# A change to a kernel

A Trainium2 kernel in raw Bass. Each change is traced through the code before it is run; then its result is given, and at the end why.

## The inputs

From the reference program:

~~~python
kernel_name = 'mk_prb_d2_jaxref_r8_40acb0'
~~~

The reference program's inputs, by name, type and shape:

~~~text
L0_attn_x: float32 [4, 512, 128]
L0_attn_W_disp: float32 [128, 256]
L0_attn_W_val: float32 [128, 128]
L0_attn_rel_pos_emb: float32 [64, 16]
L0_attn_W_strain: float32 [16, 16]
L0_attn_W_pos: float32 [16, 16]
L0_attn_W_bond: float32 [16, 1]
L0_attn_W_dmg: float32 [16, 16]
L0_attn_b_dmg: float32 [16]
L0_attn_W_dmg_out: float32 [16, 1]
L0_attn_b_dmg_out: float32 [1]
L0_attn_W_cproj: float32 [128, 128]
L0_ffn_scale: float32 [128]
L0_ffn_gate_w: float32 [16, 128]
L0_ffn_gate_b: float32 [16]
L0_ffn_mlp1_w: float32 [16, 256, 128]
L0_ffn_mlp1_b: float32 [16, 256]
L0_ffn_mlp2_w: float32 [16, 128, 128]
L0_ffn_mlp2_b: float32 [16, 128]
L1_attn_w_qkv: float32 [128, 384]
L1_attn_w_out: float32 [128, 128]
L1_ffn_rw1: float32 [128, 512]
L1_ffn_rb1: float32 [512]
L1_ffn_rw2: float32 [512, 8]
L1_ffn_rb2: float32 [8]
L1_ffn_W1: float32 [8, 128, 512]
L1_ffn_b1: float32 [8, 512]
L1_ffn_W2: float32 [8, 512, 128]
L1_ffn_b2: float32 [8, 128]
~~~

## The kernel

This version passes the check below. Parts that the changes do not touch are left out, as marked.

~~~python
from contextlib import ExitStack
import concourse.bass as bass
from concourse import mybir
F32 = mybir.dt.float32
F32R = mybir.dt.float32r
I32 = mybir.dt.int32
U32 = mybir.dt.uint32
BF16 = mybir.dt.bfloat16
ALU = mybir.AluOpType
ACT = mybir.ActivationFunctionType
AX = mybir.AxisListType
P = 128
B, T, C = 4, 512, 128
NT = T // P
TT = B * NT
H0, BD, HS = 16, 16, 8
WIN = 64
G = 2
HG = H0 // G
# ... lines 20 to 33 left out
ROWS = 4 * GROUPS * P
# ... lines 35 to 47 left out
        self.sem, self.n = sem, 0
    def inc(self, instruction, by=1):
# ... lines 50 to 71 left out
        def sem(name):
            return ctx.enter_context(nc.semaphore(name))
# ... lines 74 to 89 left out
def top_k_route(v, link, scores, route, m8, gt, eq, c0, c1, small, n_exp, k, exp_ready, exp_done):
# ... lines 91 to 98 left out
    v.tensor_reduce(small[:, 0, :], gt[:], AX.X, ALU.add)
    src, dst = eq, c0
    step = 1
    while step < n_exp:
        v.tensor_copy(dst[:, :, 0:step], src[:, :, 0:step])
        link(v.tensor_tensor(dst[:, :, step:], src[:, :, step:], src[:, :, :n_exp - step], ALU.add))
        src, dst = dst, (c1 if dst is c0 else c0)
        step *= 2
    link(v.tensor_scalar(small[:, 1, :], small[:, 0, :], -1.0, float(k), ALU.mult, ALU.add))
    need = small[:, 1, :].unsqueeze(2).to_broadcast(full)
    link(v.tensor_tensor(dst[:], src[:], need, ALU.is_le))
    link(v.tensor_tensor(dst[:], dst[:], eq[:], ALU.mult))
    link(v.tensor_tensor(gt[:], gt[:], dst[:], ALU.add))
    v.tensor_tensor(route[:], scores[:], m8[:, :, 0:1].to_broadcast(full), ALU.subtract).then_inc(exp_ready, 1)
    v.wait_ge(exp_done, 1)
    link(v.tensor_tensor(route[:], route[:], gt[:], ALU.mult))
    link(v.tensor_reduce(small[:, 0, :], route[:], AX.X, ALU.add))
    link(v.reciprocal(small[:, 1, :], small[:, 0, :]))
    return v.tensor_tensor(route[:], route[:], small[:, 1, :].unsqueeze(2).to_broadcast(full), ALU.mult)
def first_layer(nc, t_in, l0, sb, psum, sem, ident, ACC, nhalf, stats, mv, rstd, carried):
# ... lines 119 to 138 left out
        sem(n) for n in ("ad_pe", "ad_sb", "d_parts", "part1", "rest1", "part2", "part3", "ds_zero"))
# ... lines 140 to 143 left out
    with ExitStack() as su:
# ... lines 145 to 154 left out
        wblk = sb("wblk", [P, 2, HG, BD], F32, su)
        rel = sb("rel", [WIN, BD], F32, su)
        relT = sb("relT", [BD, WIN], F32, su)
        wpos = sb("wpos", [BD, HG, BD], F32, su)
# ... lines 159 to 163 left out
        mask8 = sb("mask8", [P, HG], F32, su)
        ones8 = sb("ones8", [P, HG], F32, su)
# ... lines 166 to 176 left out
        S = [psum(f"su{i}", [P, 512], su) for i in range(8)]
# ... lines 178 to 188 left out
        def _(sp):
# ... lines 190 to 192 left out
            with nc.allow_non_contiguous_dma(reason="small weights"):
                sp.dma_start(wdisp[:], wd.rearrange("k (g n) -> k g n", g=G)).then_inc(d_attn_w, 16)
                for s, n in enumerate(("L0_attn_W_strain", "L0_attn_W_dmg")):
                    sp.dma_start(wrep[:, s, :], dram_rows(t_in[n], 0, [[0, HG], [BD, BD], [1, BD]])).then_inc(d_attn_w, 16)
                for s, n in enumerate(("L0_attn_W_bond", "L0_attn_W_dmg_out")):
                    sp.dma_start(wcol[:, s:s + 1], dram_rows(t_in[n], 0, [[0, HG], [1, BD], [1, 1]])).then_inc(d_attn_w, 16)
                sp.dma_start(bdmg[:], dram_rows(t_in["L0_attn_b_dmg"], 0, [[0, HG], [1, BD], [1, 1]])).then_inc(d_attn_w, 16)
                sp.dma_start(bdo[:], dram_rows(t_in["L0_attn_b_dmg_out"], 0, [[0, P], [1, 1]])).then_inc(d_attn_w, 16)
                sp.dma_start(rel[:], t_in["L0_attn_rel_pos_emb"]).then_inc(d_attn_w, 16)
                sp.dma_start(wpos[:], dram_rows(t_in["L0_attn_W_pos"], 0, [[BD, BD], [0, HG], [1, BD]])).then_inc(d_attn_w, 16)
# ... lines 203 to 224 left out
        def _(pool):
# ... lines 226 to 231 left out
            link(pool.affine_select(out=mask8[:], in_=ones8[:], compare_op=ALU.is_ge, fill=0.0, base=0,
                                    pattern=[[-BD, HG]], channel_multiplier=1))
            pool.affine_select(out=mask8[:], in_=mask8[:], compare_op=ALU.is_ge, fill=0.0, base=BD - 1,
                               pattern=[[BD, HG]], channel_multiplier=-1).then_inc(const_ready, 1)
            pool.wait_ge(mv_ready, 1)
            link(pool.tensor_scalar(rstd[:], mv[:, :, 1], EPS, 1.0, ALU.add, ALU.mult))
# ... lines 238 to 246 left out
            link(pool.tensor_scalar(r2[:], ss[:], 1.0 / C, EPS, ALU.mult, ALU.add))
# ... lines 248 to 257 left out
        def _(v):
# ... lines 259 to 268 left out
            for t in range(TT):
                last = v.tensor_scalar(XN[:, t, :], X[:, t, :], mv[:, t, 0:1], rstd[:, t:t + 1], ALU.subtract, ALU.mult)
            last.then_inc(xn_ready, 1)
            v.wait_ge(xn_ready, 1)
            for t in range(TT):
                last = v.tensor_tensor_reduce(TF[:, t, :], XN[:, t, :], XN[:, t, :], 1.0, 0.0, ALU.mult, ALU.add,
# ... lines 275 to 278 left out
            for s in range(2):
                v.tensor_tensor(wblk[:, s, :, :], wrep[:, s, :].unsqueeze(1).to_broadcast([P, HG, BD]),
                                mask8[:].unsqueeze(2).to_broadcast([P, HG, BD]), ALU.mult)
            link(v.memset(lred[:], 0.0))
            for s in range(2):
                for a in range(4):
                    last = v.tensor_scalar(lred[:, s, a, a:32:4], mask8[:], wcol[:, s:s + 1], None, ALU.mult)
            for n in range(3):
                v.tensor_copy(eyes[32 * n:32 * n + 32, 0, :], ident[32 * n:32 * n + 32, 32 * n:32 * n + 32])
                v.tensor_scalar(eyes[32 * n:32 * n + 32, 1, :], ident[32 * n:32 * n + 32, 32 * n:32 * n + 32], -1.0, None, ALU.mult)
            v.tensor_scalar(bdo[:], bdo[:], 0.5, None, ALU.mult).then_inc(blk_ready, 1)
            v.wait_ge(r2_ready, 1)
            for t in range(TT):
                last = v.tensor_scalar(TF[:, t, :], XN[:, t, :], r2[:, t:t + 1], None, ALU.mult)
# ... lines 293 to 300 left out
            v.tensor_tensor(ACC[:], X[:], XN[:], ALU.add)
            v.wait_ge(sT_pe, 1)
            link(v.tensor_tensor(gsc[:].rearrange("p (b i) e -> p b i e", b=B),
                                 S[0][:, :].rearrange("p (i b e) -> p b i e", i=NT, b=B)[:, :, :, 0:E0],
                                 gb[:].unsqueeze(1).unsqueeze(1).to_broadcast([P, B, NT, E0]), ALU.add))
# ... lines 306 to 325 left out
                act.wait_ge(mlp_pe, i + 1)
                dst, e = (w1T, 4 * i) if i < 4 else (w2T, 4 * i - 16)
                act.activation(dst[:, e:e + 4, :].rearrange("p e c -> p (e c)"), S[6 + i % 2][:, :], ACT.Copy,
                               scale=1.0 if i < 4 else (LIMIT + 1.0) / 2).then_inc(mlp_sb, 1)
            act.wait_ge(exp_ready, 1)
            act.activation(route[:], route[:], ACT.Exp).then_inc(exp_done, 1)
            for i in range(4, 8):
                act.wait_ge(mlp_pe, i + 1)
                dst, e = (w1T, 4 * i) if i < 4 else (w2T, 4 * i - 16)
                act.activation(dst[:, e:e + 4, :].rearrange("p e c -> p (e c)"), S[6 + i % 2][:, :], ACT.Copy,
                               scale=1.0 if i < 4 else (LIMIT + 1.0) / 2).then_inc(mlp_sb, 1)
            for i in range(4):
                act.wait_ge(mzt_pe, i + 1)
                act.copy(mz[:, 4 * i:4 * i + 4, :].rearrange("p q t -> p (q t)"), S[6 + i % 2][:, 0:256]).then_inc(mzt_sb, 1)
        @block.tensor
        def _(pe):
            pe.wait_ge(const_ready, 1)
            pe.wait_ge(d_attn_w, 16 * 12)
            for g in range(G):
                last = pe.transpose(S[6][:, P * g:P * g + P], wdisp[:, g, :], ident[:])
            last.then_inc(wt_pe, 1)
            pe.wait_ge(wt_sb, 1)
            pe.wait_ge(blk_ready, 1)
            for g in range(G):
                for s in range(2):
                    at = P * (2 * g + s)
                    last = pe.matmul(S[7][:, at:at + P], wdispT[:, g, :], wblk[:, s, :, :].rearrange("p h c -> p (h c)"),
                                     start=True, stop=True)
            last.then_inc(wad_pe, 1)
            pe.wait_ge(d_gate_w, 64)
            pe.transpose(S[0][:, 0:E0], gw[:], ident[0:E0, 0:E0])
            pe.transpose(S[0][0:BD, 64:64 + WIN], rel[:], ident[0:WIN, 0:WIN])
            pe.transpose(S[0][:, 128:128 + E0], b1r[:, 0:2 * I0:2], ident[0:E0, 0:E0]).then_inc(misc_pe, 1)
            pe.wait_ge(xn_ready, 1)
            for b in range(B):
                for i in range(NT):
                    last = pe.transpose(S[2 + b][:, P * i:P * i + P], XN[:, NT * b + i, :], ident[:])
                last.then_inc(xnT_pe, 1)
            pe.wait_ge(misc_sb, 1)
            pe.matmul(S[0][:, 256:256 + WIN], wpos[:].rearrange("k h c -> k (h c)"), relT[:], start=True, stop=True).then_inc(misc_pe, 1)
            pe.wait_ge(tf_ready, 1)
            for b in range(B):
                pe.wait_ge(xnT_sb, b + 1)
                for i in range(NT):
                    last = pe.transpose(S[2 + b][:, P * i:P * i + P], TF[:, NT * b + i, :], ident[:])
                last.then_inc(tT_pe, 1)
            pe.wait_ge(misc_sb, 1)
            pe.wait_ge(tT_sb, B)
            for b in range(B):
                last = pe.matmul(S[1][32 * b:32 * b + 32, :], gwT[:], tT[:, b, :], start=True, stop=True)
            last.then_inc(gate_pe, 1)
            pe.wait_ge(wad_sb, 1)
            for i in range(8):
                if i == 2:
                    pe.wait_ge(gT_sb, 1)
                    pe.wait_ge(misc_sb, 2)
                    for n in range(NT):
                        last = pe.transpose(S[0][:, P * n:P * n + P], gscT[:, P * n:P * n + P], ident[:])
                    last.then_inc(sT_pe, 1)
                if i >= 4:
                    pe.wait_ge(ad_sb, i - 3)
                pe.matmul(S[2 + i % 4][:, :], wad[:, 0, i // 4, :], xnT[:, i % 4, PAD:PAD + T], start=True, stop=True).then_inc(ad_pe, 1)
            pe.wait_ge(d_mlp_w, 48)
            for i in range(8):
                if i >= 2:
                    pe.wait_ge(mlp_sb, i - 1)
                src, e = (w1r, 4 * i) if i < 4 else (w2r, 4 * i - 16)
                for n in range(4):
                    last = pe.transpose(S[6 + i % 2][:, P * n:P * n + P], src[:, e + n, :], ident[:])
                last.then_inc(mlp_pe, 1)
            pe.wait_ge(mt_ready, 1)
            pe.wait_ge(mlp_sb, 8)
            for i in range(4):
                if i >= 2:
                    pe.wait_ge(mzt_sb, i - 1)
                for n in range(4):
                    last = pe.transpose(S[6 + i % 2][:, WIN * n:WIN * n + WIN],
                                        mt2[:, 4 * i + n, :, :].rearrange("t n j -> t (n j)"), ident[0:WIN, 0:WIN])
                last.then_inc(mzt_pe, 1)
    items_reduced, banks_free = sem("items_reduced"), sem("banks_free")
# ... lines 406 to 412 stand in the diff
    band_pe, band_act, band_dve, vw_pe, vw_sb, nd_pe, rc_ready, att_ready = (
        sem(n) for n in ("band_pe", "band_act", "band_dve", "vw_pe", "vw_sb", "nd_pe", "rc_ready", "att_ready"))
    vp_zero, side_pe, side_sb = sem("vp_zero"), sem("side_pe"), sem("side_sb")
    for g in range(G):
        with ExitStack() as lp:
            ring = sb(f"ring{g}", [P, RING, 2, B, T], F32, lp)
            xg = sb(f"xg{g}", [P, 2, T], F32, lp)
            t2 = sb(f"t2{g}", [P, 2, T], F32, lp)
            w1s = sb(f"w1s{g}", [P, I0], F32, lp)
            DS = sb(f"DS{g}", [P, 4, B, TP], BF16, lp)
            rest = ring[:, RING - 1, 0]
            halves = ring[:, RING - 1, 1].bitcast(BF16)
            parts = (halves[:, :, 0:T], halves[:, :, T:2 * T], xg[:].bitcast(BF16).rearrange("p c (h t) -> p (c h) t", h=2))
            LG = psum(f"LG{g}", [P, 2, 2, T], lp)
            SD = psum(f"SD{g}", [P, 2, T], lp)
            PH = psum(f"PH{g}", [P, T], lp)
            PY = psum(f"PY{g}", [P, 4, C], lp)
            block = lp.enter_context(nc.Block())
            N0 = g * WIN
            Q0 = g * JQ
            U0 = g * 32
            @block.sync
            def _(sp):
                sp.wait_ge(ds_zero, g + 1)
                for n, ready in enumerate((part1, part2, part3)):
                    sp.wait_ge(ready, g + 1)
                    for q in range(4):
                        sp.dma_start(DS[32 * n:32 * n + 32, q, :, PAD:PAD + T], parts[n][32 * q:32 * q + 32]).then_inc(d_parts, 16)
            @block.gpsimd
            def _(pool):
                pool.memset(DS[0:96, :, :, 0:PAD], 0.0)
                pool.memset(DS[0:96, :, :, PAD + T:TP], 0.0).then_inc(ds_zero, 1)
                if g == 0:
                    pool.sem_inc(items_reduced, RING)
                    pool.sem_inc(banks_free, 2)
                    pool.sem_inc(y_used, 1)
                    pool.sem_inc(xg_ready, 1)
                def stage(it):
                    pool.tensor_copy(w1s[:], w1T[:, bass.ds(HG * g + it, 1), :]).then_inc(w1_staged, 1)
# ... lines 452 to 460 stand in the diff
                    slot, t0 = n % RING, first_step(j)
                    extra = bdmg[:, 0:1] if s else PT[:, j:j + 1]
                    return v.scalar_tensor_tensor(out=ring[:, slot, s, :, t0:T], in0=AD[:, s, :, j + t0:j + T],
                                                  scalar=extra, in1=AD[:, s, :, PAD + t0:PAD + T],
                                                  op0=ALU.add, op1=ALU.subtract)
                def item(n, j):
                    v.wait_ge(items_reduced, N0 + j + 1)
                    ins = strain(n, j, 0)
                    if n not in pe_items(j // 8):
                        ins = strain(n, j, 1)
                    ins.then_inc(strain_ready, 1)
                def logits(par, q):
                    v.wait_ge(th_ready, Q0 + q + 1)
                    t0 = first_step(4 * q)
                    zq = Z[:, q, t0:T]
                    v.scalar_tensor_tensor(out=zq, in0=zq, scalar=-5.0, in1=LG[:, par, 0, t0:T], op0=ALU.mult, op1=ALU.add
                                           ).then_inc(banks_free, 1)
                def glu_in(c, it, u):
# ... lines 479 to 488 stand in the diff
                        a = ACC[:, 4 * c + i, :]
                        ins = v.scalar_tensor_tensor(out=a, in0=PY[:, i, :], scalar=route[:, 4 * c + i, HG * g + it:HG * g + it + 1],
                                                     in1=a, op0=ALU.mult, op1=ALU.add)
                    ins.then_inc(y_used, 1)
# ... lines 493 to 522 stand in the diff
                v.tensor_tensor(rest, AD[:, 1, :, PAD:PAD + T], parts[0], ALU.subtract).then_inc(rest1, 1)
                strain(0, 0, 1).then_inc(strain_ready, 1)
                v.wait_ge(part2, g + 1)
                v.tensor_tensor(parts[2], rest, parts[1], ALU.subtract).then_inc(part3, 1)
                item(1, 1)
                item(2, 2)
                v.wait_ge(d_parts, 192 * (g + 1))
                glu_in(0, 0, U0)
# ... lines 531 to 536 stand in the diff
                    j, slot = 8 * it + n, n % RING
                    t0 = first_step(j)
                    act.wait_ge(strain_ready, N0 + j + 1)
                    if n not in pe_items(it):
                        tiles = ring[:, slot, :, :, t0:T]
                        act.activation(tiles, tiles, ACT.Gelu).then_inc(gelu_done, 1)
                        return
                    f = 2 * pe_item(g, it, n)
                    tiles = ring[:, slot, 0, :, t0:T]
                    act.wait_ge(sd_ready, f + 1)
                    act.activation(ring[:, slot, 1, 0:2, t0:T], SD[:, :, t0:T], ACT.Gelu, bias=bdmg[:, 0:1]).then_inc(sd_taken, 1)
                    if between:
                        between()
                    act.activation(tiles, tiles, ACT.Gelu)
                    act.wait_ge(sd_ready, f + 2)
                    act.activation(ring[:, slot, 1, 2:4, t0:T], SD[:, :, t0:T], ACT.Gelu, bias=bdmg[:, 0:1]).then_inc(gelu_done, 1)
                def tanh(par, q):
                    act.wait_ge(items_reduced, RING + N0 + 4 * q + 4)
                    t0 = first_step(4 * q)
                    act.activation(Z[:, q, t0:T], LG[:, par, 1, t0:T], ACT.Tanh,
                                   bias=bdo[:, 0:1], scale=0.5).then_inc(th_ready, 1)
                def sig(c, u):
                    act.wait_ge(xg_ready, u + 2)
# ... lines 560 to 585 stand in the diff
            def _(pe):
                def reduce(n, j, q):
                    slot, par, t0 = n % RING, (n // 4) % 2, first_step(j)
                    if n % 4 == 0:
                        pe.wait_ge(banks_free, Q0 + q + 1)
                    pe.wait_ge(gelu_done, N0 + j + 1)
                    for s in range(2):
                        for b in range(B):
                            mm = pe.matmul(LG[32 * b:32 * b + 32, par, s, t0:T], lred[:, s, n % 4, :], ring[:, slot, s, b, t0:T],
                                           start=(n % 4 == 0), stop=(n % 4 == 3))
                    mm.then_inc(items_reduced, 1)
                def strain(n, it, half):
                    if n not in pe_items(it):
                        return
                    j = 8 * it + n
                    t0 = first_step(j)
                    if half:
                        pe.wait_ge(sd_taken, pe_item(g, it, n) + 1)
                    elif n != pe_items(it)[0]:
                        pe.wait_ge(gelu_done, N0 + 8 * it + pe_items(it)[pe_items(it).index(n) - 1] + 1)
                    elif it:
                        pe.wait_ge(gelu_done, N0 + 8 * it - 8 + PE_ITEMS[-1] + 1)
                    if n == FIRST_PE_ITEMS[0] and it == 0 and half == 0:
                        pe.wait_ge(d_parts, 192 * (g + 1))
                    for sign, at in ((0, j + t0), (1, PAD + t0)):
                        for i in range(2):
                            for q in range(4):
                                mm = pe.matmul(SD[32 * q:32 * q + 32, i, t0:T], eyes[0:96, sign, :], DS[0:96, q, 2 * half + i, at:at + T - t0],
                                               start=(sign == 0), stop=(sign == 1))
                    mm.then_inc(sd_ready, 1)
                def hidden(c, u, staged):
                    pe.wait_ge(w1_staged, staged)
                    pe.wait_ge(xg_ready, u + 1)
                    pe.matmul(PH[:], w1s[:], tT[:, c, :], start=True, stop=True).then_inc(h_ready, 1)
                def expert_out(c, it, u):
                    pe.wait_ge(s_ready, u + 1)
                    pe.wait_ge(y_used, u + 1)
                    for i in range(4):
                        mm = pe.matmul(PY[:, i, :], xg[:, c % 2, P * i:P * i + P], w2T[:, bass.ds(HG * g + it, 1), :].rearrange("p o c -> p (o c)"),
                                       start=True, stop=True)
                    mm.then_inc(y_ready, 1)
# ... lines 627 to 664 stand in the diff
            zs = sb(f"zs{g}", [P, 2, NG, WIN, 4], F32, sm)
            if g == G - 1:
                rtT = sb("rtT", [E0, NT, P], F32, sm)
            wide = sb(f"wide{g}", [P, 2, NG, P, 4], F32, sm)
            wtT = sb(f"wtT{g}", [P, 32, P], F32, sm)
            mx = sb(f"mx{g}", [P, 2, 32], F32, sm)
            rc = sb(f"rc{g}", [P, 2, P], F32, sm)
            ZT = psum(f"ZT{g}", [P, JQ, P], sm)
            WB = psum(f"WB{g}", [P, 4, 4, P], sm)
            block = sm.enter_context(nc.Block())
            M0 = NT * g
            WF = WB[:].rearrange("p a n t -> p (a n) t")
            banks = (WB[:, 0], WB[:, 1], ZT[:, 0:4, :], ZT[:, 4:8, :])
            VW = ZT[:, 12:16, :].rearrange("p a c -> p (a c)")
            def scored(k):
                return WF if k % 2 else ZT[:]
            def turned(i):
                return banks[i % 4]
            def summed(k):
                return ZT[:, 8:12, :] if k % 2 else WB[:, 3]
            @block.gpsimd
            def _(pool):
                pool.memset(vp[:], 0.0).then_inc(vp_zero, 1)
                def read(k):
                    pool.wait_ge(d_out[k], 16 * (g + 1))
                    if k >= 2:
                        pool.wait_ge(band_pe, 8 * (M0 + k - 1))
                    for h in range(2):
                        rows = dram_rows(band, (k * 2 + h) * 64 * 32 * P, [[32 * P - 4, 64], [1, 32 * P]])
                        pool.dma_start(wide[64 * h:64 * h + 64, k % 2].rearrange("r g s n -> r (g s n)"), rows).then_inc(d_in[k], 16)
                for k in range(NT):
                    read(k)
            @block.sync
            def _(sp):
                def write(k):
                    sp.wait_ge(ex_ready, M0 + k + 1)
                    sp.dma_start(band[k].rearrange("p (g r) -> p g r", g=NG)[:, :, 0:4 * WIN],
                                 zs[:, k % 2].rearrange("p g s n -> p g (s n)")).then_inc(d_out[k], 16)
                for k in range(NT):
                    write(k)
            @block.vector
            def _(v):
                zh = Z[:, :, 0:WIN]
                v.tensor_tensor(zh, zh, mz[:], ALU.add).then_inc(zm_ready, 1)
                def weigh(k):
                    m, par = M0 + k, k % 2
                    v.wait_ge(zt_ready, m + 1)
                    if k >= 1:
                        v.wait_ge(ex_ready, m)
                    zt = scored(k).rearrange("p q (n j) -> p n q j", j=4)
                    v.tensor_reduce(mx[:, par], zt, AX.XY, ALU.max).then_inc(mx_ready, 1)
                    v.wait_ge(mx_ready, m + 1)
                    v.tensor_tensor(zd[:], zt, mx[:, par].unsqueeze(2).unsqueeze(3).to_broadcast([P, 32, JQ, 4]),
                                    ALU.subtract).then_inc(zs_ready, 1)
                def turn(k):
                    for i in range(1, 8, 2):
                        v.wait_ge(band_pe, 8 * (M0 + k) + i + 1)
                        v.tensor_copy(wtT[:, 4 * i:4 * i + 4, :], turned(i)).then_inc(band_dve, 1)
                def divide(k):
                    m, ti = M0 + k, ORDER[k]
                    v.wait_ge(nd_pe, m + 1)
                    v.reciprocal(rc[:], summed(k)[:, 0:2, :]).then_inc(rc_ready, 1)
                    v.wait_ge(rc_ready, m + 1)
                    v.tensor_tensor(attT[:, g, :, P * ti:P * ti + P], summed(k)[:, 2:4, :], rc[:], ALU.mult).then_inc(att_ready, 1)
                def bias(i):
                    v.wait_ge(side_pe, 2 * i + 2)
                    a = ACC[:, NT * i:NT * i + NT, :]
                    v.tensor_tensor(a, a, WB[:, 2], ALU.add).then_inc(side_sb, 1)
                for k in range(NT):
                    weigh(k)
                for k in range(NT):
                    turn(k)
                    divide(k)
                    if g == G - 1:
                        bias(k)
            @block.scalar
            def _(act):
                def weigh(k):
                    act.wait_ge(zs_ready, M0 + k + 1)
                    if k >= 2:
# ... lines 745 to 754 left out
                def values(k):
# ... lines 756 to 759 left out
                    for hh in range(4):
                        ins = act.copy(vp[:, par, :, hh:HG:4, 8 * hh:8 * hh + 8],
                                       VW.rearrange("p (n h e) -> p n h e", n=8, e=HS)[:, :, hh:HG:4, :])
# ... lines 763 to 780 left out
            def _(pe):
# ... lines 782 to 822 left out
                def gather(k):
# ... lines 824 to 830 left out
                    for bb in range(2):
                        for hh in range(4):
                            for t4 in range(4):
                                b, qd = 2 * bb + t4 // 2, t4 % 2
                                n = HG * b + 4 * qd + hh
                                pe.matmul(acc[32 * t4:32 * t4 + 32, bb, :], lones[:, hh, :], wtT[:, n, :],
                                          start=(hh == 0), stop=(hh == 3))
                    for bb in range(2):
                        for h in range(2):
                            for hh in range(4):
                                for t4 in range(4):
                                    b, qd = 2 * bb + t4 // 2, t4 % 2
                                    n = HG * b + 4 * qd + hh
# ... lines 844 to 859 left out
def second_layer(nc, t_in, out, l1, sb, psum, sem, ident, ACC, nhalf, stats, mv, rstd, carried):
# ... lines 861 to 889 left out
    gates = sb("gates", [P, K1, TT], F32, l1)
# ... lines 891 to 898 left out
    with ExitStack() as su:
# ... lines 900 to 914 left out
        S = [psum(f"sv{i}", [P, 512], su) for i in range(8)]
# ... lines 916 to 940 left out
        def _(pool):
# ... lines 942 to 949 left out
            for b in range(B):
                r = slice(NT * b, NT * b + NT)
                pool.wait_ge(mv_ready, b + 1)
                link(pool.tensor_scalar(rstd[:, r], mv[:, r, 1], EPS, 1.0, ALU.add, ALU.mult))
# ... lines 954 to 960 left out
            def pick(out_ap, in_ap, op, base, pattern, mult, fill):
                return pool.affine_select(out=out_ap, in_=in_ap, compare_op=op, fill=fill, base=base, pattern=pattern,
                                          channel_multiplier=mult)
# ... lines 964 to 966 left out
            def rows(lo, hi, dst):
# ... lines 968 to 970 left out
                link(pool.tensor_tensor(picked[:, 1, 0:2], picked[:, 0, 0:2], picked[:, 0, 2:4], ALU.add))
                link(pool.tensor_tensor(dst, picked[:, 1, 0:1], picked[:, 1, 1:2], ALU.add))
            rows(16, 23, neglo[:, 0:1])
            rows(8, 15, neglo[:, 1:2])
            link(pool.tensor_scalar(neglo[:], neglo[:], -1.0, 1.0, ALU.mult, ALU.mult))
            rows(24, 25, onesrow[:, 0:1])
            link(pool.tensor_tensor(neglo[:, 1:2], neglo[:, 1:2], onesrow[:], ALU.add))
# ... lines 978 to 985 left out
        def _(v):
            link = chain_of(v, s_dve)
            def normalised(b):
                v.wait_ge(rstd_ready, b + 1)
                for t in range(NT * b, NT * b + NT):
                    last = v.tensor_scalar(XN[:, t, :], ACC[:, t, :], mv[:, t, 0:1], rstd[:, t:t + 1], ALU.subtract, ALU.mult)
                last.then_inc(xn_ready, 1)
            for b in range(B):
                v.wait_ge(cp_pe, b + 1)
                a = ACC[:, NT * b:NT * b + NT, :]
                link(v.tensor_tensor(a, a, S[4 + b][:, :].rearrange("p (i c) -> p i c", i=NT), ALU.add))
# ... lines 997 to 1009 left out
            link(v.tensor_tensor(sc[:].rearrange("p (b i) e -> p b i e", b=B),
                                 S[0][:, :].rearrange("p (i b e) -> p b i e", i=NT, b=B)[:, :, :, 0:E1],
                                 rb2[:].unsqueeze(1).unsqueeze(1).to_broadcast([P, B, NT, E1]), ALU.add))
# ... lines 1013 to 1016 left out
            for i in range(4):
                v.wait_ge(b2_pe, i + 1)
                a = ACC[:, 4 * i:4 * i + 4, :].rearrange("p t c -> p (t c)")
                v.tensor_tensor(a, a, S[2 + i % 2][:, :], ALU.add).then_inc(b2_sb, 1)
# ... lines 1021 to 1110 left out
    def back_of(stage):
        names = []
        for Q in range(HQ * (stage - 1), HQ * stage):
# ... lines 1114 to 1434 left out
    def _(v):
        link = chain_of(v, s_disp)
        def dispatch():
# ... lines 1438 to 1443 left out
            for n in range(4):
                dst = cum[:, n % 2]
                v.tensor_copy(dst[:, 0:step, :], src[:, 0:step, :])
                link(v.tensor_tensor(dst[:, step:, :], src[:, step:, :], src[:, :TT - step, :], ALU.add))
# ... lines 1448 to 1450 left out
            link(v.scalar_tensor_tensor(out=above[:], in0=tick[:, 0:TT].unsqueeze(1).to_broadcast([P, E1, TT]), scalar=float(P),
                                        in1=total.unsqueeze(2).to_broadcast([P, E1, TT]), op0=ALU.mult, op1=ALU.is_lt))
            v.tensor_tensor(rank[:], cum[:, 0], before, ALU.add)
            link(v.tensor_reduce(held[:, 0, :], above[:], AX.X, ALU.add))
            src, step = held[:, 0], 1
            for n in range(3):
                dst = ends[:, n % 2]
                v.tensor_copy(dst[:, 0:step], src[:, 0:step])
                link(v.tensor_tensor(dst[:, step:], src[:, step:], src[:, :E1 - step], ALU.add))
                src, step = dst, 2 * step
            last = ends[:, 0, :]
            tiles = ROWS // P
            v.tensor_tensor(owner[:], last.unsqueeze(1).to_broadcast([P, tiles, E1]), tick[:].unsqueeze(2).to_broadcast([P, tiles, E1]), ALU.is_le)
            link(v.tensor_tensor(held[:, 1, :], last, held[:, 0, :], ALU.subtract))
            v.tensor_reduce(ownerf[:], owner[:], AX.X, ALU.add)
            link(v.scalar_tensor_tensor(out=rank[:], in0=held[:, 1, :].unsqueeze(1).to_broadcast(full), scalar=float(P), in1=rank[:],
                                        op0=ALU.mult, op1=ALU.add))
            v.tensor_scalar(owneri[:], ownerf[:], float(E1 - 1), None, ALU.min).then_inc(table_ready, 1)
            src, step = gt, 1
            for n in range(3):
                dst = pick1[:, n % 2]
                v.tensor_copy(dst[:, :, 0:step], src[:, :, 0:step])
                link(v.tensor_tensor(dst[:, :, step:], src[:, :, step:], src[:, :, :E1 - step], ALU.add))
                src, step = dst, 2 * step
            for k in range(K1):
                link(v.scalar_tensor_tensor(out=pick1[:, 1], in0=pick1[:, 0], scalar=float(k + 1), in1=gt[:], op0=ALU.is_equal, op1=ALU.mult))
                v.tensor_tensor(cum[:, 0], pick1[:, 1], rank[:], ALU.mult)
                link(v.tensor_tensor(cum[:, 1], pick1[:, 1], gate[:], ALU.mult))
                v.tensor_reduce(slotf[:, k, :], cum[:, 0], AX.X, ALU.add)
                link(v.tensor_reduce(gates[:, k, :], cum[:, 1], AX.X, ALU.add))
            v.tensor_copy(sloti[:], slotf[:]).then_inc(slots_ready, 1)
        def low_part(b, name):
# ... lines 1483 to 1485 left out
            v.scalar_tensor_tensor(out=dst[:, b % 2, 2 * i:2 * i + 2, :], in0=hi[slot],
                                   scalar=neglo[:, 0:1] if name[0] == "q" else neglo[:, 1:2],
                                   in1=SS[:, slot, :, :], op0=ALU.mult, op1=ALU.add).then_inc(freed[slot], 1)
# ... lines 1489 to 1493 left out
        def negative_maxima(b):
# ... lines 1495 to 1498 left out
            v.tensor_scalar(nx[:, :, :, 24].bitcast(F32R), m, -1.0, None, ALU.mult).then_inc(nx_hi, 1)
            v.wait_ge(nx_hi, b + 1)
            v.scalar_tensor_tensor(out=nx[:, :, :, 25], in0=m, scalar=-1.0, in1=nx[:, :, :, 24], op0=ALU.mult,
                                   op1=ALU.subtract).then_inc(nx_ready, 1)
        def add_maxima(b, name):
# ... lines 1504 to 1506 left out
            v.tensor_tensor(part_q, part_q.bitcast(F32), SS[:, slot, :, :], ALU.add).then_inc(freed[slot], 1)
# ... lines 1508 to 1525 left out
        def normalise(Q, so_far):
            q = Q % HQ
            v.wait_ge(inverted, so_far)
            v.tensor_tensor(AT[:, q, :], ND[:, q % 2, :], AT[:, q, :], ALU.mult).then_inc(at_ready, 1)
        def normalise_last(b, name):
            q, slot = int(name[1]), slot_of(b, name)
            filled_by(v, b, name)
            for i in range(NT):
# ... lines 1534 to 1536 left out
                v.tensor_tensor(cols, ND[:, q % 2, P * i:P * i + P], cols, ALU.mult).then_inc(last_ready, 1)
        def add_last(b):
            slot = slot_of(b, "o")
            for half in range(2):
                v.wait_ge(last_out, half + 1)
                a = ACC[:, NT * b + 2 * half:NT * b + 2 * half + 2, :].rearrange("p t c -> p (t c)")
                v.tensor_tensor(a, a, SS[:, slot, half, 0:2 * P], ALU.add).then_inc(combined, 1)
        def add_out(b):
# ... lines 1545 to 1547 left out
            v.tensor_tensor(a, a, SS[:, slot, 0, :], ALU.add).then_inc(freed[slot], 1)
        def combine(b):
            v.wait_ge(d_gather[b], 16 * NT * K1)
            if b < B - 1:
                emptied(v, b, "o")
            for k in range(K1):
                if k:
                    link(ins)
                for t in range(NT * b, NT * b + NT):
                    a = ACC[:, t, :]
                    ins = v.scalar_tensor_tensor(out=a, in0=yg[k][:, t, :], scalar=gates[:, k, t:t + 1], in1=a, op0=ALU.mult, op1=ALU.add)
            if b < B - 1:
                ins.then_inc(combined, 1)
            else:
                link(ins)
        for s in range(STAGES):
            for n in range(steps[s]):
# ... lines 1565 to 1576 left out
                if n < len(backs[s]):
# ... lines 1578 to 1588 left out
                    else:
# ... lines 1590 to 1596 left out
                        if b == B - 1 and int(name[1]) % 2 and i == 5 and Q % HQ >= 1:
                            combine(Q % HQ - 1)
                        if Q == NQ - 1 and i == 3:
                            combine(B - 1)
# ... lines 1601 to 1615 left out
~~~

## The check

Each version is built for the chip and then run in the instruction-level simulator with its race detector on. The run must end, and the outputs must be finite and agree with the reference within bounds. A version can fail by a data race, a semaphore race, a deadlock, NaN or inf, wrong values, a read of memory that it has not written, or a refusal by the build. The simulator fills memory that was never written with NaN and refuses most reads of bytes that still belong to an earlier tile.

## Change 1, to the kernel above

~~~diff
--- before.py
+++ after.py
@@ -406,7 +406,7 @@
     strain_ready, gelu_done, th_ready = sem("strain_ready"), sem("gelu_done"), sem("th_ready")
     w1_staged, h_ready, xg_ready, sig_ready, s_ready, y_ready, y_used = (
         sem(n) for n in ("w1_staged", "h_ready", "xg_ready", "sig_ready", "s_ready", "y_ready", "y_used"))
-    sd_ready, sd_taken = sem("sd_ready"), sem("sd_taken")
+    sd_ready, sd_taken, one_added = sem("sd_ready"), sem("sd_taken"), sem("one_added")
     zm_ready, zt_ready, mx_ready, zs_ready, ex_ready = (sem(n) for n in ("zm_ready", "zt_ready", "mx_ready", "zs_ready", "ex_ready"))
     d_out = [sem(f"d_skew{k}") for k in range(NT)]
     d_in = [sem(f"d_band_in{k}") for k in range(NT)]
@@ -452,9 +452,20 @@
                 stage(0)
                 for q in range(JQ - 1):
                     pool.memset(Z[:, q, 0:first_step(4 * q)], 0.0)
-                for it in range(7):
-                    pool.wait_ge(h_ready, U0 + 4 * it + 4)
-                    stage(it + 1)
+                def glu_out(c, u):
+                    pool.wait_ge(sig_ready, u + 1)
+                    pool.tensor_scalar(t2[:, c % 2, :], t2[:, c % 2, :], 1.0, 1.0, ALU.add, ALU.mult).then_inc(one_added, 1)
+                    pool.wait_ge(one_added, u + 1)
+                    pool.tensor_tensor(xg[:, c % 2, :], t2[:, c % 2, :], xg[:, c % 2, :], ALU.mult).then_inc(s_ready, 1)
+                for it in range(8):
+                    u = U0 + 4 * it
+                    glu_out(0, u)
+                    glu_out(1, u + 1)
+                    if it < 7:
+                        pool.wait_ge(h_ready, u + 4)
+                        stage(it + 1)
+                    glu_out(2, u + 2)
+                    glu_out(3, u + 3)
             @block.vector
             def _(v):
                 def strain(n, j, s):
@@ -479,10 +490,6 @@
                     v.wait_ge(h_ready, u + 1)
                     v.tensor_scalar(xg[:, c % 2, :], PH[:], b1T[:, HG * g + it:HG * g + it + 1], LIMIT,
                                     ALU.add, ALU.min).then_inc(xg_ready, 1)
-                def glu_out(c, u):
-                    v.wait_ge(sig_ready, u + 1)
-                    v.scalar_tensor_tensor(out=xg[:, c % 2, :], in0=t2[:, c % 2, :], scalar=1.0, in1=xg[:, c % 2, :],
-                                           op0=ALU.add, op1=ALU.mult).then_inc(s_ready, 1)
                 def combine(c, it, u):
                     v.wait_ge(y_ready, u + 1)
                     for i in range(4):
@@ -493,30 +500,28 @@
                 def body(it):
                     j, u, more = 8 * it, U0 + 4 * it, it < 7
                     item(3, j + 3)
-                    glu_out(0, u)
-                    item(4, j + 4)
-                    glu_in(1, it, u + 1)
                     if it:
                         logits(1, 2 * it - 1)
+                    item(4, j + 4)
+                    if it:
+                        combine(3, it - 1, u - 1)
+                    glu_in(1, it, u + 1)
+                    item(5, j + 5)
+                    item(6, j + 6)
                     combine(0, it, u)
-                    item(5, j + 5)
                     glu_in(2, it, u + 2)
-                    item(6, j + 6)
-                    glu_out(1, u + 1)
-                    glu_out(2, u + 2)
                     item(7, j + 7)
                     combine(1, it, u + 1)
                     glu_in(3, it, u + 3)
                     if more:
                         item(0, j + 8)
+                        item(1, j + 9)
                     logits(0, 2 * it)
-                    glu_out(3, u + 3)
+                    if more:
+                        item(2, j + 10)
                     combine(2, it, u + 2)
                     if more:
-                        item(1, j + 9)
                         glu_in(0, it + 1, u + 4)
-                        item(2, j + 10)
-                    combine(3, it, u + 3)
                 v.wait_ge(items_reduced, N0 + 1)
                 strain(0, 0, 0)
                 v.wait_ge(part1, g + 1)
@@ -531,6 +536,7 @@
                 for it in range(8):
                     body(it)
                 logits(1, 15)
+                combine(3, 7, U0 + 31)
             @block.scalar
             def _(act):
                 def gelu(n, it, between=None):
@@ -560,26 +566,26 @@
                     act.activation(t2[:, c % 2, :], xg[:, c % 2, :], ACT.Tanh, scale=ALPHA / 2).then_inc(sig_ready, 1)
                 def body(it):
                     u = U0 + 4 * it
+                    sig(0, u)
                     gelu(2, it)
                     gelu(3, it)
                     gelu(4, it)
                     sig(1, u + 1)
-                    sig(2, u + 2)
                     gelu(5, it)
                     gelu(6, it)
+                    sig(2, u + 2)
                     tanh(0, 2 * it)
                     sig(3, u + 3)
                     gelu(7, it)
                     if it < 7:
                         gelu(0, it + 1)
-                        gelu(1, it + 1, lambda: sig(0, u + 4))
+                        gelu(1, it + 1)
                     tanh(1, 2 * it + 1)
                 act.copy(parts[0], AD[:, 1, :, PAD:PAD + T]).then_inc(part1, 1)
                 act.wait_ge(rest1, g + 1)
                 act.copy(parts[1], rest).then_inc(part2, 1)
                 gelu(0, 0)
                 gelu(1, 0)
-                sig(0, U0)
                 for it in range(8):
                     body(it)
             @block.tensor
@@ -627,38 +633,37 @@
                 def body(it):
                     j, u, w, more = 8 * it, U0 + 4 * it, HG * g + it + 1, it < 7
                     strain(1, it, 1)
+                    if it:
+                        expert_out(3, it - 1, u - 1)
+                    strain(2, it, 0)
                     reduce(0, j, 2 * it)
-                    strain(2, it, 0)
+                    strain(2, it, 1)
                     reduce(1, j + 1, 2 * it)
-                    strain(2, it, 1)
-                    expert_out(0, it, u)
+                    hidden(1, u + 1, w)
+                    strain(4, it, 0)
                     reduce(2, j + 2, 2 * it)
-                    strain(4, it, 0)
-                    hidden(2, u + 2, w)
                     strain(4, it, 1)
                     reduce(3, j + 3, 2 * it)
+                    expert_out(0, it, u)
+                    hidden(2, u + 2, w)
                     strain(6, it, 0)
                     reduce(4, j + 4, 2 * it + 1)
                     expert_out(1, it, u + 1)
+                    strain(6, it, 1)
                     hidden(3, u + 3, w)
-                    strain(6, it, 1)
+                    strain(7, it, 0)
                     reduce(5, j + 5, 2 * it + 1)
-                    strain(7, it, 0)
+                    strain(7, it, 1)
+                    reduce(6, j + 6, 2 * it + 1)
                     expert_out(2, it, u + 2)
                     if more:
+                        strain(1, it + 1, 0)
                         hidden(0, u + 4, w + 1)
-                    strain(7, it, 1)
-                    reduce(6, j + 6, 2 * it + 1)
-                    if more:
-                        strain(1, it + 1, 0)
-                    expert_out(3, it, u + 3)
                     reduce(7, j + 7, 2 * it + 1)
-                    if more:
-                        hidden(1, u + 5, w + 1)
                 hidden(0, U0, HG * g + 1)
-                hidden(1, U0 + 1, HG * g + 1)
                 for it in range(8):
                     body(it)
+                expert_out(3, 7, U0 + 31)
         with ExitStack() as sm:
             vp = sb(f"vp{g}", [P, 2, 8, HG, 32], F32, sm)
             zd = sb(f"zd{g}", [P, 32, JQ, 4], F32, sm)
~~~

### Trace

**Step 1. Hunks in order.**
- Semaphores: adds `one_added`.
- Pool: `glu_out` moves here as two instructions on `t2[:, c % 2]` and `xg[:, c % 2]`. `stage(it + 1)` now sits between `glu_out(1)` and `glu_out(2)`.
- DVE: `glu_out` is removed. `item`, `logits`, `combine` and `glu_in` are reordered. `combine(3)` slips into the next body, with a tail `combine(3, 7, U0 + 31)`.
- ACT: `sig(0)` opens each body, `sig(2)` follows `gelu(6)`, and the `between` callback is dropped.
- PE: `expert_out(3)` slips one body. `hidden(1)` moves into its own body. The strain and reduce calls are reordered, with a tail `expert_out`. PSUM touched: LG, SD, PH, PY.

**Step 2. Are the new Pool instructions legal and correct?** Operands are `t2` and `xg`, both F32 SBUF, so GpSimd's lack of PSUM access does not matter. `(t2 + 1.0) * 1.0`, then times `xg`, equals the old `(t2 + 1) * xg`. The second instruction reads what the first wrote. `pool.wait_ge(one_added, u + 1)` separates them, as the Trainium skill's "GPSIMD Engine Reference" asks when another core's output is read. Counts: g=0 gives u=0..31 and waits 1..32; g=1 starts with U0=32 and waits 33..64. There is one increment per call and no other incrementer.

**Step 3. Who orders `t2` and `xg` now that three engines write them?**
- `sig(c)` waits `xg_ready >= u + 2`, which is one initial increment plus u+1 `glu_in`s. It therefore reads the finished `glu_in`.
- Pool waits `sig_ready >= u + 1`, so ACT's read of `xg` ends before Pool overwrites it.
- `glu_in(2)` overwrites `xg[0]`. DVE has just done `combine(0)`, whose `y_ready` wait follows `expert_out(0)`, whose `s_ready` wait follows Pool's second instruction.
- `sig(2)` overwrites `t2[0]` after `xg_ready` for `glu_in(2)`, hence after Pool's reads.
- The other pairs hold too: `combine(1)` precedes `glu_in(3)`, `combine(2)` precedes `glu_in(0')`, and `combine(3, it - 1)` precedes `glu_in(1)`.

The DVE block lost the wait on `sig_ready`. DVE no longer touches `t2`, and its writes to `xg` rest on the chain above. At the start `parts[2]` aliases `xg`; `v.wait_ge(d_parts, 192 * (g + 1))` precedes the first `glu_in`.

**Step 4. PH, PY and w1s.** `hidden(c, u)` waits `xg_ready >= u + 1`, so `glu_in(u - 1)` has emptied PH. `hidden` order is 0, then 1, 2, 3, 0' per body: 32 per g, matching `h_ready`. `expert_out(u)` waits `y_used >= u + 1`: one initial plus u combines. The tail combine brings `y_used` to 33 after g=0, as U0+1=33 needs in g=1. `stage(it + 1)` waits `h_ready >= u + 4`, so all four hiddens have read `w1s`; `hidden(0, u + 4, w + 1)` waits for the new weights. Each ACC block's next combine follows a `y_ready` whose `expert_out` waited for earlier combines.

**Step 5. Are counted semaphores still in item order?** DVE items run 3,4,5,6,7,0',1',2'. ACT gelus run 2..7,0',1'. PE reduces run 0..7. Strain halves run 1b,2a,2b,4a,4b,6a,6b,7a,7b,1'a, with non-members returning at once. `PE_ITEMS`, `FIRST_PE_ITEMS` and `RING` are in left-out lines. The calls show 1 is a steady member, since the old `between` carried `sig(0)`, and not a first-body one, since `strain(1, 0, 0)` is never called. SD reuse is guarded by `gelu_done` for the previous member, and `sd_taken` for the second half.

**Step 6. First body, run for progress.** PE: `hidden(0)` passes on the initial `xg_ready`. DVE does items 0..2 and `glu_in(0)`; `item(3, 3)` needs `items_reduced >= N0 + 4`, which the initial increment of RING meets for a ring of four. ACT does gelu 0, 1 and `sig(0)`. If 2 is a first member, `strain(2, 0, 0)` waits for `d_parts`, fed by part1..part3, none depending on later PE work; its second half waits `sd_taken` from `gelu(2)`, whose predecessor `sig(0)` needs only `glu_in(0)`. Reduce 0 then frees item 4, and reduce 1 with `hidden(1)` frees `glu_in(1)`. No cycle appears.

**Step 7. Middle body, it=3 (j=24, u=12 for g=0).**
- PE `strain(1,3,1)` needs `sd_taken` from ACT's `gelu(1)`, at the end of the previous ACT body. `expert_out(3, 2, 11)` needs `s_ready >= 12`, from Pool, whose `sig(3)` came before `gelu(7)`, and `y_used >= 12`, from `combine(2, 2)`, which needs only reduce 6 and `expert_out(2)`.
- `reduce(0, 24, 6)` needs `banks_free >= 7`: two plus logits 0..4. `logits(0, 4)` is in the previous DVE body.
- `reduce(4, 28, 7)` needs 8, hence `logits(1, 5)`, now before item 4. Its tanh needs reduce 7 of it=2, already issued.
- `hidden(1)` needs `glu_in(0)`. `glu_in(1)` then follows item 4 (reduce 0) and `combine(3, 2)`.
- `strain(4,·,1)` needs `gelu(4)`'s first half, reachable after gelu 3.
- `expert_out(0)` needs Pool's `glu_out(0)`. `hidden(2)` needs `glu_in(1)`.
- `expert_out(1)` needs `sig(1)`, after gelu 4, and `combine(0)`, after items 5 and 6 (reduces 1 and 2). `strain(6,·,1)` needs gelu 6's first half, which precedes `sig(2)` on ACT.
- `hidden(3)` needs `glu_in(2)`, behind `combine(0)` only.

**Step 8. Does Pool's early wait block `expert_out(2)`?** Pool stops at `h_ready >= 16` before `glu_out(2)`. `hidden(3)` precedes `expert_out(2)` on PE and depends on `expert_out(1)`, served by `glu_out(1)` before the stop. That question resolves cleanly. `strain(7,·,1)` needs gelu 7, behind `sig(3)`, thus `glu_in(3)`, thus `combine(1)` and `hidden(3)`, both earlier.

**Step 9. End of the body.** `expert_out(2)` needs `sig(2)` and `combine(1)`. `strain(1, 4, 0)` needs gelu 7. `hidden(0')` needs `glu_in(3)` and the stage. Reduce 7 needs gelu 7. DVE items 0', 1', 2' need reduces 4, 5, 6; `logits(0)` needs tanh 0 after reduce 3. ACT's `gelu(1')` gets its second half at the start of the next PE body, and tanh 1 needs reduce 7. `sig(0')` needs `glu_in(0')`, behind `expert_out(2)` and `hidden(0')`.

**Step 10. Last body.** With it=7 no item, stage, strain or hidden runs ahead. `logits(1, 15)` follows tanh 15, and `combine(3, 7, U0 + 31)` meets `expert_out(3, 7, U0 + 31)`, which waits `s_ready` U0+32, Pool's last increment.

**Step 11. Collisions in LG.** Tanh reads `LG[:, par, 1]`, then logits reads `LG[:, par, 0]` after `th_ready`. PE rewrites that parity only after `banks_free`. The moved logits keep this.

**Step 12. Weighing.** No fault emerged. The riskiest new access is Pool's in-place write of `t2` and `xg` against ACT's and DVE's next writes, closed by `v.wait_ge(y_ready, u + 1)` in `combine` ahead of each reuse. The remaining doubts are the unseen item constants and the total number of semaphores. The forecast is a pass.

Verdict before the run: it passes the check (chance of passing: 89 in 100).

### Result

The version passed the check. It also gave the right result on a Trainium2 chip.

## Why change 1 passed

A near version failed with a data race:

~~~text
RaceCondition: Single-core race (core 0)
WRITE(xg0) without proper synchronization with prior op WRITE(xg0) which is Pool instruction #54, but this WRITE is only synchronized with Pool instructions through #52.
Prior Instruction I-580 :  PL TensorTensor wait:S[one_added]>=4 out=[dt.float32@xg0_set+512:[[1024, 128], [1, 512]]] in=[dt.float32@t20_set+512:[[1024, 128], [1, 512]], dt.float32@xg0_set+512:[[1024, 128], [1, 512]]] op=AluOpType.mult  update:S[s_ready]++1
[cut]
~~~

From that version to this one (the hunks that bear on the fault; 4 others are left out):

~~~diff
--- before.py
+++ after.py
@@ -501,11 +501,14 @@
                     j, u, more = 8 * it, U0 + 4 * it, it < 7
                     item(3, j + 3)
+                    if it:
+                        logits(1, 2 * it - 1)
                     item(4, j + 4)
                     if it:
-                        logits(1, 2 * it - 1)
+                        combine(3, it - 1, u - 1)
+                    glu_in(1, it, u + 1)
+                    item(5, j + 5)
+                    item(6, j + 6)
+                    combine(0, it, u)
                     glu_in(2, it, u + 2)
-                    item(5, j + 5)
-                    combine(0, it, u)
-                    item(6, j + 6)
                     item(7, j + 7)
                     combine(1, it, u + 1)
@@ -513,13 +516,11 @@
                     if more:
                         item(0, j + 8)
-                        glu_in(0, it + 1, u + 4)
-                    combine(2, it, u + 2)
-                    if more:
                         item(1, j + 9)
-                        glu_in(1, it + 1, u + 5)
                     logits(0, 2 * it)
                     if more:
                         item(2, j + 10)
-                    combine(3, it, u + 3)
+                    combine(2, it, u + 2)
+                    if more:
+                        glu_in(0, it + 1, u + 4)
                 v.wait_ge(items_reduced, N0 + 1)
                 strain(0, 0, 0)
@@ -640,35 +634,35 @@
                     j, u, w, more = 8 * it, U0 + 4 * it, HG * g + it + 1, it < 7
                     strain(1, it, 1)
+                    if it:
+                        expert_out(3, it - 1, u - 1)
+                    strain(2, it, 0)
                     reduce(0, j, 2 * it)
-                    strain(2, it, 0)
+                    strain(2, it, 1)
                     reduce(1, j + 1, 2 * it)
-                    strain(2, it, 1)
+                    hidden(1, u + 1, w)
+                    strain(4, it, 0)
+                    reduce(2, j + 2, 2 * it)
+                    strain(4, it, 1)
+                    reduce(3, j + 3, 2 * it)
                     expert_out(0, it, u)
                     hidden(2, u + 2, w)
-                    strain(4, it, 0)
-                    reduce(2, j + 2, 2 * it)
-                    hidden(3, u + 3, w)
-                    strain(4, it, 1)
-                    reduce(3, j + 3, 2 * it)
                     strain(6, it, 0)
                     reduce(4, j + 4, 2 * it + 1)
                     expert_out(1, it, u + 1)
                     strain(6, it, 1)
+                    hidden(3, u + 3, w)
+                    strain(7, it, 0)
                     reduce(5, j + 5, 2 * it + 1)
-                    expert_out(2, it, u + 2)
-                    strain(7, it, 0)
-                    if more:
-                        hidden(0, u + 4, w + 1)
                     strain(7, it, 1)
                     reduce(6, j + 6, 2 * it + 1)
+                    expert_out(2, it, u + 2)
                     if more:
-                        hidden(1, u + 5, w + 1)
                         strain(1, it + 1, 0)
+                        hidden(0, u + 4, w + 1)
                     reduce(7, j + 7, 2 * it + 1)
-                    expert_out(3, it, u + 3)
                 hidden(0, U0, HG * g + 1)
-                hidden(1, U0 + 1, HG * g + 1)
                 for it in range(8):
                     body(it)
+                expert_out(3, 7, U0 + 31)
         with ExitStack() as sm:
             vp = sb(f"vp{g}", [P, 2, 8, HG, 32], F32, sm)
~~~

The delicate place is reuse of an `xg` half that Pool now rewrites. `glu_in(1, it, u + 1)` overwrites the half that `glu_out(3, …)` of the previous body finished. Here DVE runs `combine(3, it - 1, u - 1)` first. Its `v.wait_ge(y_ready, u + 1)` follows `expert_out(3)`, which follows Pool's `s_ready`. PE order gives a second guard: `hidden(1, u + 1, w)` stands after `expert_out(3, it - 1, u - 1)`, so `h_ready` covers it too.

The near version had neither. DVE ran `glu_in(1, it + 1, u + 5)` before `combine(3, it, u + 3)`, and PE ran `hidden(1, u + 5, w + 1)` before `expert_out(3, it, u + 3)`. The message's prior write waits `one_added` >= 4, so it is `glu_out(3, 3)`, Pool #54, in the upper half of `xg0`. The later write is known only through #52, likely `glu_out(2, 2)` through `expert_out(2)`. The unnamed writer is likely `glu_in(1, 1, 5)`.

The near version's early `glu_in(2)` and `glu_in(0)` were still covered, because their `hidden` stood after `expert_out(0)` and `expert_out(2)` on PE. The rule, from code and message: a write by another engine to the same half of `xg` must be ordered after Pool's last write, here by a semaphore chain.

The trace in hindsight. The forecast was right. Step 3 decided it: it lists each reuse pair, including "`combine(3, it - 1)` precedes `glu_in(1)`", the pair the near version broke. It did not notice the second guard in PE order.

Step 7 is false at "which needs only reduce 6 and `expert_out(2)`": `combine(2)` also stands behind `logits(0, 2 * it)`, hence tanh 0 and reduce 3, and behind `glu_in(3)`. No cycle results. Its "behind `combine(0)` only" omits that `glu_in(2)` itself waits `h_ready` from `hidden(2)`, earlier on PE.

Steps 5, 6, 7 and 9 rest on left-out `RING` and `PE_ITEMS`: a ring of four, and 7 as last member. The pass settles those progress doubts and the semaphore total.

To carry over. When a read-modify-write of a shared buffer moves to another engine and its consumers are reordered, check for each half that the next overwrite stands behind a wait reached only after that engine's last write, through the consumer's `combine` or through a `hidden` issued after `expert_out`.
